# A change to a kernel

A Trainium2 kernel in Tile. Each change is traced through the code before it is run; then its result is given, and at the end why.

## The inputs

From the reference program:

~~~python
kernel_name = 'mk_seq_postln_d1_jaxref_r4_c9e7ab'
_drawn_inputs = setup_inputs
def setup_inputs(seed: int=0):
    np.random.seed(seed)
    _w = jnp.asarray
    def _L0_attn_setup():
        import jax, jax.numpy as jnp
        import numpy as np
        B, T, D_MODEL, D_STATE = (8, 512, 256, 64)
        key = jax.random.key(seed)
        ks = jax.random.split(key, 11)
        def lecun(k, shape):
            fan_in = shape[0]
            return jax.random.normal(k, shape, jnp.float32) / jnp.sqrt(jnp.float32(fan_in))
        return {'x': jax.random.normal(ks[0], (B, T, D_MODEL), jnp.float32), 'W_in': lecun(ks[1], (D_MODEL, D_STATE)), 'b_in': jnp.zeros((D_STATE,), jnp.float32), 'W_gate': lecun(ks[2], (D_MODEL, D_MODEL)), 'b_gate': jnp.zeros((D_MODEL,), jnp.float32), 'A': lecun(ks[3], (D_STATE, D_STATE)), 'Bm': lecun(ks[4], (D_STATE, D_STATE)), 'C': lecun(ks[5], (D_MODEL, D_STATE)), 'D': lecun(ks[6], (D_MODEL, D_STATE)), 'W_out': lecun(ks[7], (D_MODEL, D_MODEL)), 'b_out': jnp.zeros((D_MODEL,), jnp.float32)}
    _L0_attn_in = _L0_attn_setup()
    def _L0_ffn_setup():
        import jax, jax.numpy as jnp
        import numpy as np
        def _binarize(w):
            alpha = jax.lax.stop_gradient(jnp.mean(jnp.abs(w), axis=1, keepdims=True))
            bw = alpha * jnp.sign(w)
            return w + jax.lax.stop_gradient(bw - w)
        key = jax.random.key(seed)
        k1, k2, k3, k4, k5 = jax.random.split(key, 5)
        D, H = (256, 1024)
        x = jax.random.normal(k1, (64, 196, D), dtype=jnp.float32)
        w1 = jax.random.normal(k2, (H, D), dtype=jnp.float32) * 0.02
        b1 = jax.random.normal(k3, (H,), dtype=jnp.float32) * 0.02
        w2 = jax.random.normal(k4, (D, H), dtype=jnp.float32) * 0.02
        b2 = jax.random.normal(k5, (D,), dtype=jnp.float32) * 0.02
        return {'x': x, 'w1': w1, 'b1': b1, 'w2': w2, 'b2': b2}
    _L0_ffn_in = _L0_ffn_setup()
    _d = {'L0_attn_x': _L0_attn_in['x'], 'L0_attn_W_in': _L0_attn_in['W_in'], 'L0_attn_b_in': _L0_attn_in['b_in'], 'L0_attn_W_gate': _L0_attn_in['W_gate'], 'L0_attn_b_gate': _L0_attn_in['b_gate'], 'L0_attn_A': _L0_attn_in['A'], 'L0_attn_Bm': _L0_attn_in['Bm'], 'L0_attn_C': _L0_attn_in['C'], 'L0_attn_D': _L0_attn_in['D'], 'L0_attn_W_out': _L0_attn_in['W_out'], 'L0_attn_b_out': _L0_attn_in['b_out'], 'L0_ffn_w1': _L0_ffn_in['w1'], 'L0_ffn_b1': _L0_ffn_in['b1'], 'L0_ffn_w2': _L0_ffn_in['w2'], 'L0_ffn_b2': _L0_ffn_in['b2']}
    _x0 = _d['L0_attn_x']
    _d['L0_attn_x'] = jax.random.normal(jax.random.fold_in(jax.random.key(seed), 1), (2, 4096, 256), dtype=_x0.dtype)
    del _x0
    return _d
def setup_inputs(seed=0):
    import zlib
    import numpy as np
    out = dict(_drawn_inputs(seed))
    spreads = {'L0_attn_b_in': (0.0, 0.52), 'L0_attn_b_gate': (0.0, 0.727), 'L0_attn_b_out': (0.0, 0.1)}
    factors = {'L0_ffn_b1': 8.0, 'L0_ffn_b2': 2.923}
    for name, (base, spread) in spreads.items():
        noise = np.random.default_rng([zlib.crc32(name.encode()), seed]).standard_normal(out[name].shape)
        drawn = base * np.exp(spread * noise) if base else spread * noise
        out[name] = jnp.asarray(drawn.astype(out[name].dtype))
    for name, factor in factors.items():
        out[name] = (out[name] * factor).astype(out[name].dtype)
    return out
~~~

## The kernel

This version passes the check below.

~~~python
from contextlib import ExitStack
import concourse.bass as bass
import concourse.tile as tile
from concourse import mybir
from concourse._compat import with_exitstack
from concourse.masks import make_identity
FP = mybir.dt.float32
FR = mybir.dt.float32r
I32 = mybir.dt.int32
AF = mybir.ActivationFunctionType
ALU = mybir.AluOpType
AX = mybir.AxisListType
PSUM = bass.MemoryType.PSUM
P = 128
B, T, DM, S, H = 2, 4096, 256, 64, 1024
KD = DM // P
KH = H // P
SEG = 64
L = T // SEG
WARM = 48
N = 512
HN = N // 2
SPC = N // SEG
NC = L // SPC
TB = N // P
EPS = 1e-5
TOL = 2.0**-20
TGB = 10
XTB = 7
OB = 1
ROWS = (slice(0, S), slice(S, P))
@with_exitstack
def gated_recurrence_then_binary_ffn(
    ctx: ExitStack,
    tc: tile.TileContext,
    x: bass.AP,
    xT: bass.AP,
    W_in: bass.AP,
    b_in: bass.AP,
    W_gate: bass.AP,
    b_gate: bass.AP,
    AB: bass.AP,
    CD: bass.AP,
    W_out: bass.AP,
    b_out: bass.AP,
    w1: bass.AP,
    w1T: bass.AP,
    b1: bass.AP,
    w2T: bass.AP,
    b2: bass.AP,
    out: bass.AP,
):
    nc = tc.nc
    cp = ctx.enter_context(tc.tile_pool(name="const", bufs=1))
    xp = ctx.enter_context(tc.tile_pool(name="xin", bufs=2))
    wk = ctx.enter_context(tc.tile_pool(name="work", bufs=2))
    sm = ctx.enter_context(tc.tile_pool(name="small", bufs=4))
    p_s = ctx.enter_context(tc.tile_pool(name="p_s", bufs=1, space=PSUM))
    p_m = ctx.enter_context(tc.tile_pool(name="p_m", bufs=1, space=PSUM))
    p_1 = ctx.enter_context(tc.tile_pool(name="p_1", bufs=3, space=PSUM))
    p_2 = ctx.enter_context(tc.tile_pool(name="p_2", bufs=1, space=PSUM))
    st = [cp.tile([P, L + 1, SEG], FP, name=f"st{b}") for b in range(B)]
    h_of = [st[b][ROWS[b]] for b in range(B)]
    u_of = [st[b][ROWS[1 - b]] for b in range(B)]
    w_in = cp.tile([P, KD, S], FP, name="w_in")
    ab = cp.tile([P, B, S], FP, name="ab")
    cd = cp.tile([P, B, DM], FP, name="cd")
    w_gate = cp.tile([P, KD, DM], FP, name="w_gate")
    w_out = cp.tile([P, KD, DM], FP, name="w_out")
    sg1 = cp.tile([P, KD, H], FR, name="sg1")
    sg2 = cp.tile([P, KH, DM], FR, name="sg2")
    bin_c = cp.tile([P, 1], FP, name="bin_c")
    bg_c = cp.tile([P, KD], FP, name="bg_c")
    b1_c = cp.tile([P, KH], FP, name="b1_c")
    al1 = cp.tile([P, KH], FP, name="al1")
    al2 = wk.tile([P, 2, DM], FP, tag="y", name="al2", bufs=1)
    bo_r = cp.tile([P, DM], FP, name="bo_r")
    b2_r = cp.tile([P, DM], FP, name="b2_r")
    al2_r = cp.tile([P, DM], FP, name="al2_r")
    ident = cp.tile([P, P], FP, name="ident")
    ones = cp.tile([P, P], FP, name="ones")
    neg_half = cp.tile([P, TB], FP, name="neg_half")
    cnt = cp.tile([P, 2], FP, name="cnt")
    flag = cp.tile([1, 1], I32, name="flag")
    x_tiles = {}
    def load_xT(b, c):
        t = xp.tile([P, KD, N], FP, tag="xt", name=f"xt{b}_{c}", bufs=XTB)
        nc.sync.dma_start(out=t, in_=xT[b, c])
        x_tiles[b, c] = t
    u_order = [(i + (L - WARM) // SPC) % NC for i in range(NC)]
    nc.scalar.dma_start(out=w_in, in_=W_in)
    load_xT(0, u_order[0])
    load_xT(1, u_order[0])
    nc.scalar.dma_start(out=bin_c, in_=b_in)
    nc.scalar.dma_start(out=ab, in_=AB)
    nc.scalar.dma_start(out=bg_c, in_=b_gate)
    nc.scalar.dma_start(out=w_gate, in_=W_gate)
    for b in range(B):
        nc.gpsimd.memset(h_of[b][:, L - WARM, :], 0.0)
        nc.gpsimd.memset(h_of[b][:, 0, 0:1], 0.0)
    nc.gpsimd.memset(ones, 1.0)
    nc.gpsimd.memset(neg_half, -0.5)
    make_identity(nc, ident)
    nc.vector.tensor_scalar(bg_c, bg_c, 0.5, None, ALU.mult)
    def u_chunk(c):
        ps = p_1.tile([P, N], FP, tag="h", name=f"ps_u{c}")
        for k in range(KD):
            for i in range(2):
                for b in range(B):
                    nc.tensor.matmul(
                        ps[ROWS[1 - b], bass.ts(i, HN)],
                        w_in[:, k, :],
                        x_tiles[b, c][:, k, bass.ts(i, HN)],
                        start=k == 0 and i == 0,
                        stop=k == KD - 1,
                        skip_group_check=True,
                    )
                if k == KD - 1 and i == 1:
                    for b in range(B):
                        r = ROWS[1 - b]
                        nc.vector.tensor_scalar(
                            u_of[b][:, bass.ts(c, SPC), :].rearrange("p j k -> p (j k)"),
                            ps[r, :],
                            bin_c[r, :],
                            None,
                            ALU.add,
                        )
                yield
    p_h = p_s.tile([P, SEG], FP, name="ps_s")
    def steps(j):
        for b in range(B):
            nc.tensor.matmul(
                p_h[ROWS[b], :], ab[:, b, :], st[b][:, j, :], start=True, stop=True
            )
        for b in range(B):
            nc.scalar.activation(h_of[b][:, j + 1, :], p_h[ROWS[b], :], AF.Tanh)
    def first_states():
        for b in range(B):
            nc.scalar.copy(h_of[b][:, 0, 1:SEG], h_of[b][:, L, 0 : SEG - 1])
    def compare():
        d = cp.tile([P, SEG - 1], FP, name="d")
        for b in range(B):
            r = ROWS[b]
            nc.vector.tensor_sub(d[r, :], h_of[b][:, L, 0 : SEG - 1], h_of[b][:, 0, 1:SEG])
        nc.vector.tensor_mul(d, d, d)
        nc.vector.tensor_scalar(d, d, TOL * TOL, None, ALU.is_le)
        nc.vector.tensor_reduce(cnt[:, 0:1], d, AX.X, ALU.add)
        ps = p_1.tile([P, N], FP, tag="h", name="ps_cnt")
        nc.tensor.matmul(ps[0:1, 0:1], ones[:, 0:1], cnt[:, 0:1], start=True, stop=True)
        nc.vector.tensor_copy(flag, ps[0:1, 0:1])
    def load_weights():
        nc.sync.dma_start(out=cd, in_=CD)
        nc.sync.dma_start(out=w_out, in_=W_out)
        nc.sync.dma_start(out=bo_r, in_=b_out.partition_broadcast(P))
        nc.sync.dma_start(out=b2_r, in_=b2.partition_broadcast(P))
        nc.sync.dma_start(out=b1_c, in_=b1)
        nc.vector.tensor_scalar(w_out, w_out, 0.5, None, ALU.mult)
        nc.vector.tensor_scalar(bo_r, bo_r, 0.5, None, ALU.mult)
    def signs(dst, src, nm):
        for i in range(2):
            neg = wk.tile([P, N], FP, tag="o", name=f"neg{nm}_{i}", bufs=1)
            nc.vector.tensor_scalar(neg, src[:, bass.ts(i, N)], 0.0, None, ALU.is_lt)
            nc.vector.scalar_tensor_tensor(
                dst[:, bass.ts(i, N)], src[:, bass.ts(i, N)], 0.0, neg, ALU.is_gt, ALU.subtract
            )
    def load_w1(i):
        half = slice(i * KH // 2, (i + 1) * KH // 2)
        t = wk.tile([P, KH // 2, DM], FP, tag="h", name=f"w1n{i}")
        nc.sync.dma_start(out=t, in_=w1[:, half, :])
        nc.vector.tensor_reduce(al1[:, half], t, AX.X, ALU.add, apply_absolute_value=True)
        nc.vector.tensor_scalar(al1[:, half], al1[:, half], 1.0 / DM, None, ALU.mult)
        t = wk.tile([P, H], FP, tag="h", name=f"w1t{i}")
        nc.sync.dma_start(out=t, in_=w1T[:, i, :])
        signs(sg1[:, i, :], t, f"a{i}")
    def load_w2(i):
        half = slice(i * KH // 2, (i + 1) * KH // 2)
        t = wk.tile([P, KH // 2, DM], FP, tag="h", name=f"w2t{i}")
        nc.sync.dma_start(out=t, in_=w2T[:, half, :])
        nc.vector.tensor_reduce(
            al2[:, i, :], t.rearrange("p j d -> p d j"), AX.X, ALU.add, apply_absolute_value=True
        )
        signs(
            sg2[:, half, :].rearrange("p j d -> p (j d)"), t.rearrange("p j d -> p (j d)"), f"b{i}"
        )
    def mean_w2():
        ps = p_1.tile([P, N], FP, tag="h", name="ps_al2")
        for i in range(2):
            nc.tensor.matmul(ps[:, :DM], ones, al2[:, i, :], start=i == 0, stop=i == 1)
        nc.vector.tensor_scalar(al2_r, ps[:, :DM], 1.0 / H, None, ALU.mult)
        yield
    def stats(r, name, blocks=range(TB)):
        cut = slice(blocks[0], blocks[-1] + 1)
        bs = sm.tile([P, TB, 6], FP, tag="bs", name=f"bs_{name}")
        mv = sm.tile([P, TB, 2], FP, tag="mv", name=f"mv_{name}")
        rs = sm.tile([P, TB], FP, tag="rs", name=f"rs_{name}")
        for i in blocks:
            nc.vector.bn_stats(bs[:, i, :], r[:, i, :])
        for i in blocks:
            nc.vector.bn_aggr(mv[:, i, :], bs[:, i, :])
        nc.vector.tensor_scalar(rs[:, cut], mv[:, cut, 1], EPS, None, ALU.add)
        nc.gpsimd.tensor_tensor(rs[:, cut], rs[:, cut], neg_half[:, cut], ALU.pow)
        return mv, rs
    class Chunk:
        def __init__(self, b, c, name, at=lambda a, b, c: a[b, c], x_tile=None):
            self.b, self.c, self.nm, self.at, self.xt = b, c, name, at, x_tile
        def load_x(self):
            self.xt = xp.tile([P, KD, N], FP, tag="xt", name=f"xt_{self.nm}", bufs=XTB)
            nc.sync.dma_start(out=self.xt, in_=self.at(xT, self.b, self.c))
        def load(self):
            b, c, nm = self.b, self.c, self.nm
            self.hu = xp.tile([P, N], FP, tag="hu", name=f"hu{nm}", bufs=3)
            for r, src in (
                (ROWS[b], h_of[b][:, bass.ds(c * SPC + 1, SPC), :]),
                (ROWS[1 - b], u_of[b][:, bass.ds(c * SPC, SPC), :]),
            ):
                nc.sync.dma_start(out=self.hu[r, :], in_=src.rearrange("p j k -> p (j k)"))
            self.xn = xp.tile([P, TB, DM], FP, tag="xn", name=f"xn{nm}", bufs=4)
            nc.sync.dma_start(out=self.xn, in_=self.at(x, b, c))
            nc.gpsimd.tensor_tensor(
                self.xn, self.xn, bo_r.unsqueeze(1).to_broadcast([P, TB, DM]), ALU.add
            )
        def gate(self):
            self.t = wk.tile([P, KD, N], FP, tag="tg", name=f"tg{self.nm}", bufs=TGB)
            for m in range(KD):
                ps = p_1.tile([P, N], FP, tag="h", name=f"ps_g{self.nm}_{m}")
                for k in range(KD):
                    for i in range(2):
                        nc.tensor.matmul(
                            ps[:, bass.ts(i, HN)],
                            w_gate[:, k, bass.ts(m, P)],
                            self.xt[:, k, bass.ts(i, HN)],
                            start=k == 0 and i == 0,
                            stop=k == KD - 1,
                            skip_group_check=True,
                        )
                        if k == KD - 1 and i == 1:
                            nc.scalar.activation(
                                self.t[:, m, :], ps, AF.Tanh, bias=bg_c[:, m : m + 1], scale=0.5
                            )
                        yield
        def mix(self):
            nm, xt_ = self.nm, self.xt
            ps = p_m.tile([P, KD, N], FP, tag="m", name=f"ps_y{nm}")
            for m in range(KD):
                nc.tensor.matmul(
                    ps[:, m, :], cd[:, self.b, bass.ts(m, P)], self.hu, start=True, stop=True
                )
                if m < KD - 1:
                    yield
            d = wk.tile([P, KD, N], FP, tag="y", name=f"d{nm}", bufs=1)
            nc.vector.tensor_sub(d, ps, xt_)
            nc.vector.scalar_tensor_tensor(d, self.t, 1.0, d, ALU.add, ALU.mult)
            y = self.y = self.t
            nc.vector.scalar_tensor_tensor(y, xt_, 2.0, d, ALU.mult, ALU.add)
            yield
        def project(self, half):
            nm = self.nm
            if half == 0:
                self.ps_z = p_m.tile([P, TB, DM], FP, tag="m", name=f"ps_z{nm}")
            last = (half + 1) * TB // 2 - 1
            for i in range(half * TB // 2, last + 1):
                for k in range(KD):
                    nc.tensor.matmul(
                        self.ps_z[:, i, :],
                        self.y[:, k, bass.ts(i, P)],
                        w_out[:, k, :],
                        start=k == 0,
                        stop=k == KD - 1,
                    )
                if i < last:
                    yield
            if half == 1:
                x1 = self.x1 = self.xn
                nc.vector.scalar_tensor_tensor(x1, self.xn, 2.0, self.ps_z, ALU.mult, ALU.add)
                self.st1 = stats(x1, f"a{nm}")
            yield
        def norm(self):
            mv, rs = self.st1
            nm = sm.tile([P, TB], FP, tag="nm", name=f"nm_{self.nm}")
            nc.vector.scalar_tensor_tensor(nm, mv[:, :, 0], -1.0, rs, ALU.mult, ALU.mult)
            for i in range(TB):
                r = self.x1[:, i, :]
                nc.scalar.activation(r, r, AF.Identity, bias=nm[:, i : i + 1], scale=rs[:, i : i + 1])
            yield
        def turn(self):
            nm = self.nm
            ps = p_m.tile([P, KD, N], FP, tag="m", name=f"ps_t{nm}")
            for k in range(KD):
                for i in range(TB):
                    nc.tensor.transpose(
                        ps[:, k, bass.ts(i, P)], self.x1[:, i, bass.ts(k, P)], ident
                    )
            self.hi = wk.tile([P, KD, N], FR, tag="xhi", name=f"xhi{nm}")
            self.lo = wk.tile([P, KD, N], FR, tag="xlo", name=f"xlo{nm}")
            nc.scalar.copy(self.hi, ps)
            nc.vector.tensor_sub(self.lo, ps, self.hi.bitcast(FP))
            nc.gpsimd.tensor_tensor(
                self.x1, self.x1, b2_r.unsqueeze(1).to_broadcast([P, TB, DM]), ALU.add
            )
            self.h = {}
            yield
        def up(self, g):
            nm = f"{self.nm}_{g}"
            h = wk.tile([P, 2, N], FP, tag="h", name=f"h{nm}")
            for i in range(2):
                j = 2 * g + i
                ps = p_1.tile([P, N], FP, tag="h", name=f"ps_h{nm}_{i}")
                for n, (k, part) in enumerate((k, p) for k in range(KD) for p in (self.hi, self.lo)):
                    nc.tensor.matmul(
                        ps,
                        sg1[:, k, bass.ts(j, P)],
                        part[:, k, :],
                        start=n == 0,
                        stop=n == 2 * KD - 1,
                    )
                nc.scalar.activation(
                    h[:, i, :],
                    ps,
                    AF.Gelu,
                    bias=b1_c[:, j : j + 1],
                    scale=al1[:, j : j + 1],
                )
                if i == 0:
                    yield
            hi = wk.tile([P, 2, N], FR, tag="hhi", name=f"hhi{nm}", bufs=3)
            lo = wk.tile([P, 2, N], FR, tag="hlo", name=f"hlo{nm}", bufs=3)
            nc.scalar.copy(hi, h)
            nc.vector.tensor_sub(lo, h, hi.bitcast(FP))
            self.h[g] = hi, lo
            yield
        def down_part(self, j, tb):
            for part in self.h[j // 2]:
                nc.tensor.matmul(
                    self.ps_o[:, tb, :],
                    part[:, j % 2, bass.ts(tb, P)],
                    sg2[:, j, :],
                    start=j == 0 and part is self.h[j // 2][0] and tb % 2 == 0,
                    stop=j == KH - 1 and part is self.h[j // 2][1],
                    skip_group_check=True,
                )
        def scale(self, blocks=range(TB)):
            cut = slice(blocks[0], blocks[-1] + 1)
            self.o = wk.tile([P, TB, DM], FP, tag="o", name=f"o{self.nm}_{blocks[0]}", bufs=OB)
            row = al2_r.unsqueeze(1).to_broadcast([P, len(blocks), DM])
            nc.vector.tensor_tensor(self.o[:, cut, :], self.ps_o[:, cut, :], row, ALU.mult)
        def add(self, blocks=range(TB)):
            cut = slice(blocks[0], blocks[-1] + 1)
            nc.vector.tensor_add(self.x1[:, cut, :], self.x1[:, cut, :], self.o[:, cut, :])
            self.st2 = stats(self.x1, f"b{self.nm}_{blocks[0]}", blocks)
            yield
        def store(self, blocks=range(TB)):
            cut = slice(blocks[0], blocks[-1] + 1)
            mv, rs = self.st2
            for i in blocks:
                r = self.x1[:, i, :]
                nc.vector.tensor_scalar(
                    r, r, mv[:, i, 0:1], rs[:, i : i + 1], ALU.subtract, ALU.mult
                )
            nc.sync.dma_start(
                out=self.at(out, self.b, self.c)[:, cut, :], in_=self.x1[:, cut, :]
            )
            yield
        def down(self, g):
            nm = self.nm
            if g == 0:
                self.ps_o = p_2.tile([P, TB, DM], FP, tag="o", name=f"ps_o{nm}")
            for i in range(2):
                for tb in range(TB):
                    self.down_part(2 * g + i, tb)
                if i == 0:
                    yield
            if g == KH // 2 - 1:
                self.scale()
            yield
        def down_end(self):
            for tb in range(TB):
                one = range(tb, tb + 1)
                for j in range(KH // 2, KH):
                    self.down_part(j, tb)
                if tb > 0:
                    yield from self.store(range(tb - 1, tb))
                self.scale(one)
                yield from self.add(one)
            yield from self.store(one)
        def redo(self):
            self.load_x()
            self.load()
            for what, n in (("gate", 0), ("mix", 0), ("project", 2), ("norm", 0), ("turn", 0)):
                for args in [(i,) for i in range(n)] or [()]:
                    for _ in getattr(self, what)(*args):
                        pass
            for g in range(KH // 2):
                for what in (self.up, self.down):
                    for _ in what(g):
                        pass
            for what in (self.add, self.store):
                for _ in what():
                    pass
    ch = [Chunk(b, c, f"{b}_{c}") for c in range(NC) for b in range(B)]
    COST = {"u": 450, "gate": 430, "mix": 860, "project": 860, "turn": 430, "up": 860, "down": 860}
    plan = [("warm", j) for j in range(L - WARM, L)] + [("main", j) for j in range(L)]
    done = 0
    since = 0
    have_u = 0
    def next_steps():
        nonlocal done, since
        kind, j = plan[done]
        if kind == "main" and j == 0:
            first_states()
        steps(j)
        done += 1
        since = 0
    def emit(what, pieces, pace):
        nonlocal since
        for _ in pieces:
            since += COST.get(what, 0)
            if since >= pace and done < min(have_u, len(plan)):
                next_steps()
    def do(i, what, *args, pace=2800):
        if not 0 <= i < len(ch):
            return
        if what == "load":
            need = WARM + (ch[i].c + 1) * SPC
            while done < need:
                next_steps()
            ch[i].load()
        elif what == "load_x":
            ch[i].load_x()
        else:
            emit(what, getattr(ch[i], what)(*args), pace)
    ET = mybir.EngineType
    early = [i for c in u_order for i in (2 * c, 2 * c + 1) if c < NC - 3]
    with tc.manual_schedule(engines={ET.PE, ET.Activation, ET.DVE}):
        gates = iter([piece for i in early for piece in [i] * 8])
        gens = {}
        def gate_pieces(n):
            for _ in range(n):
                i = next(gates, None)
                if i is None:
                    return
                if i not in gens:
                    ch[i].xt = x_tiles[ch[i].b, ch[i].c]
                    gens[i] = ch[i].gate()
                next(gens[i], None)
                yield
        for n, c in enumerate(u_order):
            if n + 1 < NC:
                for b in range(B):
                    load_xT(b, u_order[n + 1])
            if n == 1:
                load_weights()
            if 2 <= n < 6:
                load_w1(n - 2) if n < 4 else load_w2(n - 4)
            emit("u", u_chunk(c), 400)
            have_u += SPC if n < NC - 2 else 0
            if n == NC - 2:
                have_u = WARM + SPC
            if n == NC - 1:
                have_u = len(plan)
            emit("gate", gate_pieces((8, 8, 8, 8, 8, 6, 2, 8)[n]), 400)
        do(0, "load", pace=400)
        do(1, "load", pace=400)
        emit("gate", gate_pieces(4), 400)
        emit("", mean_w2(), 400)
        do(0, "mix", pace=800)
        emit("gate", gate_pieces(6), 400)
        do(0, "project", 0, pace=800)
        do(0, "project", 1, pace=800)
        emit("gate", gate_pieces(4), 400)
        do(1, "mix", pace=800)
        emit("gate", gate_pieces(5), 400)
        do(0, "norm")
        emit("gate", gate_pieces(5), 400)
        do(0, "turn", pace=800)
        do(2, "load", pace=800)
        do(0, "up", 0)
        do(1, "project", 0, pace=800)
        do(1, "project", 1, pace=800)
        for c in range(len(ch)):
            do(c + 4, "load_x")
            if c:
                do(c, "up", 0)
            do(c - 1, "down", 2)
            do(c + 3, "load")
            do(c + 1, "norm")
            do(c + 2, "mix")
            do(c, "up", 1)
            do(c - 1, "down", 3)
            do(c + 1, "turn")
            do(c - 1, "add")
            if c < 6:
                do(c + 10, "load_x")
                do(c + 10, "gate")
            do(c, "up", 2)
            do(c - 1, "store")
            do(c, "down", 0)
            do(c + 2, "project", 0)
            do(c, "up", 3)
            do(c, "down", 1)
            do(c + 2, "project", 1)
        do(len(ch) - 1, "down_end")
        while done < len(plan):
            next_steps()
        compare()
    hs = [cp.tile([P, L + 1], FP, name=f"hs{b}") for b in range(B)]
    met = nc.values_load(flag, min_val=0, max_val=B * S * (SEG - 1))
    with tc.If(met < B * S * (SEG - 1)):
        for b in range(B):
            nc.vector.memset(hs[b][ROWS[b], L : L + 1], 0.0)
        with tc.For_i(0, SEG, 1) as k:
            for b in range(B):
                nc.vector.tensor_copy(hs[b][ROWS[b], 0:1], hs[b][ROWS[b], L : L + 1])
                nc.vector.tensor_copy(
                    hs[b][ROWS[1 - b], 0:L].unsqueeze(2), u_of[b][:, 0:L, bass.ds(k, 1)]
                )
            for j in range(L):
                for b in range(B):
                    nc.tensor.matmul(
                        p_h[ROWS[b], 0:1], ab[:, b, :], hs[b][:, j : j + 1], start=True, stop=True
                    )
                for b in range(B):
                    nc.scalar.activation(hs[b][ROWS[b], j + 1 : j + 2], p_h[ROWS[b], 0:1], AF.Tanh)
            for b in range(B):
                nc.vector.tensor_copy(
                    h_of[b][:, 1 : L + 1, bass.ds(k, 1)], hs[b][ROWS[b], 1 : L + 1].unsqueeze(2)
                )
        for b in range(B):
            with tc.For_i(0, NC, 1) as c:
                again = Chunk(b, c, f"{b}_s", lambda a, b, c: a[b, bass.ds(c, 1)].squeeze(0))
                again.redo()
def kernel(**inputs):
    import numpy as np
    import concourse.bacc as bacc
    from concourse.bass_utils import run_bass_kernel_spmd
    v = {k.removeprefix("L0_"): np.asarray(a) for k, a in inputs.items()}
    rows = lambda a, n: np.ascontiguousarray(a.reshape(n, P, -1).transpose(1, 0, 2))
    both = lambda a, b: np.stack([np.concatenate([a, b], 0), np.concatenate([b, a], 0)], 1)
    xs = v["attn_x"].reshape(B, SEG, L, DM).transpose(0, 2, 1, 3).reshape(B, NC, N, DM)
    arrays = {
        "x": xs.reshape(B, NC, TB, P, DM).transpose(0, 1, 3, 2, 4),
        "xT": xs.reshape(B, NC, N, KD, P).transpose(0, 1, 4, 3, 2),
        "W_in": rows(v["attn_W_in"], KD),
        "b_in": np.concatenate([v["attn_b_in"]] * 2).reshape(P, 1),
        "W_gate": rows(v["attn_W_gate"], KD),
        "b_gate": v["attn_b_gate"].reshape(KD, P).T,
        "AB": both(v["attn_A"], v["attn_Bm"]),
        "CD": both(v["attn_C"].T, v["attn_D"].T),
        "W_out": rows(v["attn_W_out"], KD),
        "b_out": v["attn_b_out"],
        "w1": rows(v["ffn_w1"], KH),
        "w1T": rows(v["ffn_w1"].T, KD),
        "b1": v["ffn_b1"].reshape(KH, P).T,
        "w2T": rows(v["ffn_w2"].T, KH),
        "b2": v["ffn_b2"],
    }
    arrays = {f"in_{k}": np.ascontiguousarray(a) for k, a in arrays.items()}
    nc = bacc.Bacc("TRN2", target_bir_lowering=False, num_devices=1)
    args = [
        nc.dram_tensor(k, a.shape, mybir.dt.from_np(a.dtype), kind="ExternalInput").ap()
        for k, a in arrays.items()
    ]
    args.append(nc.dram_tensor("out_y", (B, NC, P, TB, DM), FP, kind="ExternalOutput").ap())
    with tile.TileContext(nc) as tc:
        gated_recurrence_then_binary_ffn(tc, *args)
    r = run_bass_kernel_spmd(nc, [arrays], core_ids=[0])
    y = r.results[0]["out_y"].transpose(0, 1, 3, 2, 4).reshape(B, L, SEG, DM)
    return np.ascontiguousarray(y.transpose(0, 2, 1, 3).reshape(B, T, DM))
~~~

## The check

Each version is built for the chip and then run in the instruction-level simulator with its race detector on. The run must end, and the outputs must be finite and agree with the reference within bounds. A version can fail by a data race, a semaphore race, a deadlock, NaN or inf, wrong values, a read of memory that it has not written, or a refusal by the build. The simulator fills memory that was never written with NaN and refuses most reads of bytes that still belong to an earlier tile. Tile gives a tile its slot at its first write; tiles of one tag take their slots in the order in which the code first writes them, while other ready work may be reordered; a deadlock over slots is found when the kernel is built.

## Change 1, to the kernel above

~~~diff
--- before.py
+++ after.py
@@ -84,13 +84,16 @@
     flag = cp.tile([1, 1], I32, name="flag")
     x_tiles = {}
     def load_xT(b, c):
-        t = xp.tile([P, KD, N], FP, tag="xt", name=f"xt{b}_{c}", bufs=XTB)
-        nc.sync.dma_start(out=t, in_=xT[b, c])
-        x_tiles[b, c] = t
+        x_tiles[b, c] = xp.tile([P, KD, N], FP, tag="xt", name=f"xt{b}_{c}", bufs=XTB)
+        nc.sync.dma_start(out=x_tiles[b, c], in_=xT[b, c])
     u_order = [(i + (L - WARM) // SPC) % NC for i in range(NC)]
     nc.scalar.dma_start(out=w_in, in_=W_in)
-    load_xT(0, u_order[0])
-    load_xT(1, u_order[0])
+    for k in range(KD):
+        for b in range(B):
+            c = u_order[0]
+            if k == 0:
+                x_tiles[b, c] = xp.tile([P, KD, N], FP, tag="xt", name=f"xt{b}_{c}", bufs=XTB)
+            nc.sync.dma_start(out=x_tiles[b, c][:, k, :], in_=xT[b, c][:, k, :])
     nc.scalar.dma_start(out=bin_c, in_=b_in)
     nc.scalar.dma_start(out=ab, in_=AB)
     nc.scalar.dma_start(out=bg_c, in_=b_gate)
@@ -154,34 +157,49 @@
         nc.sync.dma_start(out=bo_r, in_=b_out.partition_broadcast(P))
         nc.sync.dma_start(out=b2_r, in_=b2.partition_broadcast(P))
         nc.sync.dma_start(out=b1_c, in_=b1)
+    def halve_weights():
         nc.vector.tensor_scalar(w_out, w_out, 0.5, None, ALU.mult)
         nc.vector.tensor_scalar(bo_r, bo_r, 0.5, None, ALU.mult)
     def signs(dst, src, nm):
         for i in range(2):
-            neg = wk.tile([P, N], FP, tag="o", name=f"neg{nm}_{i}", bufs=1)
+            neg = wk.tile([P, N], FP, tag="xlo", name=f"neg{nm}_{i}")
             nc.vector.tensor_scalar(neg, src[:, bass.ts(i, N)], 0.0, None, ALU.is_lt)
             nc.vector.scalar_tensor_tensor(
                 dst[:, bass.ts(i, N)], src[:, bass.ts(i, N)], 0.0, neg, ALU.is_gt, ALU.subtract
             )
-    def load_w1(i):
-        half = slice(i * KH // 2, (i + 1) * KH // 2)
-        t = wk.tile([P, KH // 2, DM], FP, tag="h", name=f"w1n{i}")
-        nc.sync.dma_start(out=t, in_=w1[:, half, :])
-        nc.vector.tensor_reduce(al1[:, half], t, AX.X, ALU.add, apply_absolute_value=True)
-        nc.vector.tensor_scalar(al1[:, half], al1[:, half], 1.0 / DM, None, ALU.mult)
-        t = wk.tile([P, H], FP, tag="h", name=f"w1t{i}")
-        nc.sync.dma_start(out=t, in_=w1T[:, i, :])
-        signs(sg1[:, i, :], t, f"a{i}")
-    def load_w2(i):
-        half = slice(i * KH // 2, (i + 1) * KH // 2)
-        t = wk.tile([P, KH // 2, DM], FP, tag="h", name=f"w2t{i}")
-        nc.sync.dma_start(out=t, in_=w2T[:, half, :])
-        nc.vector.tensor_reduce(
-            al2[:, i, :], t.rearrange("p j d -> p d j"), AX.X, ALU.add, apply_absolute_value=True
-        )
-        signs(
-            sg2[:, half, :].rearrange("p j d -> p (j d)"), t.rearrange("p j d -> p (j d)"), f"b{i}"
-        )
+    w_tiles = {}
+    def load_w(n):
+        half = bass.ts(n % 2, KH // 2)
+        if n < 2:
+            t = wk.tile([P, H], FP, tag="h", name=f"w1t{n}")
+            nc.sync.dma_start(out=t, in_=w1T[:, n, :])
+            t2 = wk.tile([P, KH // 2, DM], FP, tag="xhi", name=f"w1n{n}")
+            nc.sync.dma_start(out=t2, in_=w1[:, half, :])
+            w_tiles[n] = t, t2
+        else:
+            t = wk.tile([P, KH // 2, DM], FP, tag="h", name=f"w2t{n}")
+            nc.sync.dma_start(out=t, in_=w2T[:, half, :])
+            w_tiles[n] = t, None
+    def prepare_w(n):
+        half = bass.ts(n % 2, KH // 2)
+        t, t2 = w_tiles[n]
+        if n < 2:
+            nc.vector.tensor_reduce(al1[:, half], t2, AX.X, ALU.add, apply_absolute_value=True)
+            nc.vector.tensor_scalar(al1[:, half], al1[:, half], 1.0 / DM, None, ALU.mult)
+            signs(sg1[:, n, :], t, f"a{n}")
+        else:
+            nc.vector.tensor_reduce(
+                al2[:, n % 2, :],
+                t.rearrange("p j d -> p d j"),
+                AX.X,
+                ALU.add,
+                apply_absolute_value=True,
+            )
+            signs(
+                sg2[:, half, :].rearrange("p j d -> p (j d)"),
+                t.rearrange("p j d -> p (j d)"),
+                f"b{n}",
+            )
     def mean_w2():
         ps = p_1.tile([P, N], FP, tag="h", name="ps_al2")
         for i in range(2):
@@ -203,6 +221,7 @@
     class Chunk:
         def __init__(self, b, c, name, at=lambda a, b, c: a[b, c], x_tile=None):
             self.b, self.c, self.nm, self.at, self.xt = b, c, name, at, x_tile
+            self.borrow = False
         def load_x(self):
             self.xt = xp.tile([P, KD, N], FP, tag="xt", name=f"xt_{self.nm}", bufs=XTB)
             nc.sync.dma_start(out=self.xt, in_=self.at(xT, self.b, self.c))
@@ -220,7 +239,8 @@
                 self.xn, self.xn, bo_r.unsqueeze(1).to_broadcast([P, TB, DM]), ALU.add
             )
         def gate(self):
-            self.t = wk.tile([P, KD, N], FP, tag="tg", name=f"tg{self.nm}", bufs=TGB)
+            tag, bufs = ("hlo", 3) if self.borrow else ("tg", TGB)
+            self.t = wk.tile([P, KD, N], FP, tag=tag, name=f"tg{self.nm}", bufs=bufs)
             for m in range(KD):
                 ps = p_1.tile([P, N], FP, tag="h", name=f"ps_g{self.nm}_{m}")
                 for k in range(KD):
@@ -323,8 +343,12 @@
                 if i == 0:
                     yield
             hi = wk.tile([P, 2, N], FR, tag="hhi", name=f"hhi{nm}", bufs=3)
-            lo = wk.tile([P, 2, N], FR, tag="hlo", name=f"hlo{nm}", bufs=3)
             nc.scalar.copy(hi, h)
+            self.h[g] = h, hi
+            yield
+        def low(self, g):
+            h, hi = self.h[g]
+            lo = wk.tile([P, 2, N], FR, tag="hlo", name=f"hlo{self.nm}_{g}", bufs=3)
             nc.vector.tensor_sub(lo, h, hi.bitcast(FP))
             self.h[g] = hi, lo
             yield
@@ -348,9 +372,9 @@
             nc.vector.tensor_add(self.x1[:, cut, :], self.x1[:, cut, :], self.o[:, cut, :])
             self.st2 = stats(self.x1, f"b{self.nm}_{blocks[0]}", blocks)
             yield
-        def store(self, blocks=range(TB)):
+        def store(self, blocks=range(TB), of=None):
             cut = slice(blocks[0], blocks[-1] + 1)
-            mv, rs = self.st2
+            mv, rs = of or self.st2
             for i in blocks:
                 r = self.x1[:, i, :]
                 nc.vector.tensor_scalar(
@@ -377,10 +401,11 @@
                 one = range(tb, tb + 1)
                 for j in range(KH // 2, KH):
                     self.down_part(j, tb)
+                self.scale(one)
+                before = self.st2 if tb > 0 else None
+                yield from self.add(one)
                 if tb > 0:
-                    yield from self.store(range(tb - 1, tb))
-                self.scale(one)
-                yield from self.add(one)
+                    yield from self.store(range(tb - 1, tb), before)
             yield from self.store(one)
         def redo(self):
             self.load_x()
@@ -390,7 +415,7 @@
                     for _ in getattr(self, what)(*args):
                         pass
             for g in range(KH // 2):
-                for what in (self.up, self.down):
+                for what in (self.up, self.low, self.down):
                     for _ in what(g):
                         pass
             for what in (self.add, self.store):
@@ -403,20 +428,22 @@
     since = 0
     have_u = 0
     def next_steps():
-        nonlocal done, since
+        nonlocal done
         kind, j = plan[done]
         if kind == "main" and j == 0:
             first_states()
         steps(j)
         done += 1
-        since = 0
     def emit(what, pieces, pace):
         nonlocal since
         for _ in pieces:
             since += COST.get(what, 0)
-            if since >= pace and done < min(have_u, len(plan)):
-                next_steps()
+            if since >= pace:
+                since = min(since - pace, pace // 2)
+                if done < min(have_u, len(plan)):
+                    next_steps()
     def do(i, what, *args, pace=2800):
+        nonlocal since
         if not 0 <= i < len(ch):
             return
         if what == "load":
@@ -429,7 +456,8 @@
         else:
             emit(what, getattr(ch[i], what)(*args), pace)
     ET = mybir.EngineType
-    early = [i for c in u_order for i in (2 * c, 2 * c + 1) if c < NC - 3]
+    early = [2 * c + b for c in (2, 3, 4, 5, 0, 1) for b in range(B)]
+    ch[0].borrow = ch[1].borrow = True
     with tc.manual_schedule(engines={ET.PE, ET.Activation, ET.DVE}):
         gates = iter([piece for i in early for piece in [i] * 8])
         gens = {}
@@ -450,36 +478,41 @@
             if n == 1:
                 load_weights()
             if 2 <= n < 6:
-                load_w1(n - 2) if n < 4 else load_w2(n - 4)
-            emit("u", u_chunk(c), 400)
-            have_u += SPC if n < NC - 2 else 0
-            if n == NC - 2:
-                have_u = WARM + SPC
-            if n == NC - 1:
-                have_u = len(plan)
-            emit("gate", gate_pieces((8, 8, 8, 8, 8, 6, 2, 8)[n]), 400)
-        do(0, "load", pace=400)
-        do(1, "load", pace=400)
-        emit("gate", gate_pieces(4), 400)
+                load_w(n - 2)
+            emit("u", u_chunk(c), 730)
+            if n < NC - 2:
+                have_u += SPC
+            else:
+                have_u = WARM + SPC if n == NC - 2 else len(plan)
+            if n == 2:
+                halve_weights()
+            if 3 <= n < 7:
+                prepare_w(n - 3)
+            emit("gate", gate_pieces((10, 10, 10, 10, 10, 7, 7, 0)[n]), 730)
+        do(0, "load", pace=800)
+        do(1, "load", pace=800)
+        emit("gate", gate_pieces(8), 800)
         emit("", mean_w2(), 400)
         do(0, "mix", pace=800)
-        emit("gate", gate_pieces(6), 400)
+        emit("gate", gate_pieces(8), 800)
         do(0, "project", 0, pace=800)
         do(0, "project", 1, pace=800)
-        emit("gate", gate_pieces(4), 400)
+        emit("gate", gate_pieces(4), 800)
         do(1, "mix", pace=800)
-        emit("gate", gate_pieces(5), 400)
+        emit("gate", gate_pieces(6), 800)
         do(0, "norm")
-        emit("gate", gate_pieces(5), 400)
+        emit("gate", gate_pieces(6), 800)
         do(0, "turn", pace=800)
-        do(2, "load", pace=800)
         do(0, "up", 0)
-        do(1, "project", 0, pace=800)
-        do(1, "project", 1, pace=800)
+        do(1, "project", 0)
+        do(1, "project", 1)
+        do(0, "low", 0)
+        do(2, "load")
         for c in range(len(ch)):
             do(c + 4, "load_x")
             if c:
                 do(c, "up", 0)
+                do(c, "low", 0)
             do(c - 1, "down", 2)
             do(c + 3, "load")
             do(c + 1, "norm")
@@ -487,21 +520,24 @@
             do(c, "up", 1)
             do(c - 1, "down", 3)
             do(c + 1, "turn")
+            do(c, "low", 1)
             do(c - 1, "add")
-            if c < 6:
-                do(c + 10, "load_x")
-                do(c + 10, "gate")
+            if c < 4:
+                do(c + 12, "load_x")
+                do(c + 12, "gate")
             do(c, "up", 2)
+            do(c, "low", 2)
             do(c - 1, "store")
             do(c, "down", 0)
             do(c + 2, "project", 0)
             do(c, "up", 3)
             do(c, "down", 1)
+            do(c, "low", 3)
             do(c + 2, "project", 1)
+            if c == len(ch) - 4:
+                assert done == len(plan)
+                compare()
         do(len(ch) - 1, "down_end")
-        while done < len(plan):
-            next_steps()
-        compare()
     hs = [cp.tile([P, L + 1], FP, name=f"hs{b}") for b in range(B)]
     met = nc.values_load(flag, min_val=0, max_val=B * S * (SEG - 1))
     with tc.If(met < B * S * (SEG - 1)):
~~~

### Trace

1. Hunks in the diff's order.
 - `load_xT` stores its tile straight into `x_tiles`. The first two xT tiles (tag "xt", 7 slots) load in four half DMAs.
 - `halve_weights` is split from `load_weights`. `neg` moves from tag "o" to "xlo".
 - `load_w1`/`load_w2` become `load_w` (DMA; tags "h", "xhi") and `prepare_w` (DVE).
 - `Chunk.borrow` makes `gate` take its `t` from tag "hlo" (3 slots) instead of "tg" (10).
 - `up` is split into `up` and `low`; `store` takes `of`; `down_end` delays the store; `redo` adds `low`.
 - `emit` and `next_steps` change how `since` is counted.
 - `early` becomes chunks 4..11, 0, 1, 2, 3, with chunks 0 and 1 borrowing. Piece counts change; late gates become `c + 12` for `c < 4`; `compare()` moves to c == 12 behind an assert.

2. Split xT loads. KD=2, B=2: four DMAs write `[:, 0, :]` and `[:, 1, :]` of both tiles of chunk column 2. Together they cover each tile, and `u_chunk` reads only k slices that were written. The tiles are entered in the dictionary at k == 0. This closes.

3. Weights. `load_w` runs at n = 2..5 and `prepare_w` at n = 3..6, always one trip later, so `w_tiles[n]` exists. Tag "h" has two slots: w1t0 (n=2), w1t1 (n=3), w2t2 (n=4), w2t3 (n=5). The third needs `prepare_w(0)`, traced at n=3 before `load_w(2)`; the fourth needs `prepare_w(1)` at n=4. Tag "xhi" gets two tiles of 4*256*4 = 4096 bytes, the size of xhi itself. `neg` is 2048 bytes in a 4096-byte slot. `al2` halves: n % 2 gives 0 and 1 for n = 2, 3. `halve_weights` at n=2 follows the load at n=1. No fault.

4. Is `x_tiles` short of slots? 64 gate pieces fall in the u phase: cumulative 10, 20, 30, 40, 50, 57, 64, 64. Chunk 4 ends at piece 8 and chunk 11 at 64. At n=4 the loads of chunks 14 and 15 find live chunks 9, 10, 11, 12, 13: seven with the new ones, exactly XTB. At n=5, chunks 10, 11, 14, 15 plus 0, 1 make six. Nothing waits on a later piece.

5. `low` and tag "hlo". `down(c, 0)` and `down(c, 1)` come after low 0 and low 1; `down(c, 2)` and `down(c, 3)` run in the next trip, after low 2 and low 3. So `self.h[g]` is (hi, lo) at each reading. Live lo tiles at `low(c, 0)`: (c-1, 2), (c-1, 3), (c, 0), three for three slots. For the borrowing chunks, t0 and t1 are last read by `do(1, "project", 1)`, and `do(0, "low", 0)` stands after it. This place closes.

6. The assert. `plan` has 48 + 64 = 112 steps. At c=12, `do(c + 3, "load")` is chunk 15, with c=7 and need = 48 + 8*8 = 112, and the `while` loop runs to that. The assert holds, and `compare()` then reads a finished state.

7. `down_end`: `before = self.st2` holds the previous block's statistics, taken before `add` replaces them, and `store(range(tb-1, tb), before)` uses them. "bs"/"mv"/"rs" have four slots; two are live. Sound.

8. Tag "tg" with ten slots. Which tiles hold it when the loop begins? Pieces after the u phase: 8 + 8 + 4 + 6 + 6 = 32, so 64 + 32 = 96 = 12 chunks of 8. All twelve early gates are written before the loop. Chunks 0 and 1 took "hlo". Chunks 4..11, 2 and 3 took "tg": 8 + 2 = 10, every slot.

9. When is the first of them released? `y = self.y = self.t` in `mix`, and the last reader is `project(…, 1)`, through `self.y[:, k, bass.ts(i, P)]`. Before the loop only chunks 0 and 1 are projected, and those hold no "tg" slot. At c=0 the order is: `do(2, "mix")`, up(0,1), turn(1), low(0,1), then
 `if c < 4: do(c + 12, "load_x"); do(c + 12, "gate")`,
 then up(0,2), low(0,2), down(0,0), `do(c + 2, "project", 0)`, up(0,3), down(0,1), low(0,3), `do(c + 2, "project", 1)`.
 Chunk 12 does not borrow, so its `t` is an eleventh "tg" tile, while 2..11 are all still unread by their project. The earliest release is chunk 2's, at the end of this same trip. In the old code the late gate at c=0 was chunk 10, and chunks 0 and 1 had already given back "tg" slots.

10. Can the writer simply wait for that release? The first write to chunk 12's `t` is `nc.scalar.activation(self.t[:, m, :], ps, AF.Tanh, ...)` on ScalarE, inside `manual_schedule` over PE, Activation and DVE, so each of those engines keeps the written order. The release needs the PE matmuls of project(2, 1), placed after up(0,2). PE fills "h" of `p_1` (3 slots) with ps_g12_0, ps_g12_1 and up(0,2)'s first `ps`. The fourth tile, up(0,2)'s second `ps`, needs ps_g12_0 back, which only the waiting tanh reads. Apart from that, up(0,2)'s gelus queue behind the tanh; PE is inside `manual_schedule` too and keeps the written order, so PE cannot reach project(2, 1) by passing up(0,2).

11. Could another tile free the slot? Chunks 4..11 reach `mix` only at c = 2 and later, and 3 at c=1. None is ahead of the tanh on ScalarE. The cycle is: tanh of gate 12 waits for project(2, 1), which follows up(0,2) on PE, which waits for the tanh.

12. Weighing: the other places close. The slot cycle on "tg" depends on no timing, since ten tiles are live on every schedule and the engine orders are fixed. Builds of this kind find slot deadlocks while scheduling, so the forecast is a deadlock reported at build, at gate 12 in the trip c=0.

Verdict before the run: it deadlocks (chance of passing: 4 in 100).

### Result

The version deadlocked.

~~~text
DeadlockException: Deadlock detected!
Tile xn0_2_1123 (needed by I-1124, InstDMACopy from kernel.py::237) is waiting for a slot of tag 'xn' of pool 'xin' (bufs=4); all of that tag's slots are held by xn0_0_624, xn0_1_893, xn1_0_630, xn1_1_901.
Tile hu0_3_1638 (needed by I-1639, InstDMACopy from kernel.py::235) is waiting for a slot of tag 'hu' of pool 'xin' (bufs=3); all of that tag's slots are held by hu0_2_1120, hu1_1_898, hu1_2_1379.
Tile tg0_6_958 (needed by I-964, InstActivation from kernel.py::257) is waiting for a slot of tag 'tg' of pool 'work' (bufs=10); all of that tag's slots are held by tg0_1_749, tg0_2_141, tg0_3_235, tg0_4_361, tg0_5_460, tg1_1_793, tg1_2_174, tg1_3_293, tg1_4_427, tg1_5_525.
Tile ps_h0_0_2_1_982 (needed by I-983, InstMatmult from kernel.py::329) is waiting for a slot of tag 'h' of pool 'p_1' (bufs=3); all of that tag's slots are held by ps_g0_6_0_959, ps_g0_6_1_965, ps_h0_0_2_0_976.
Tile xt_1_7_1728 (needed by I-1729, InstDMACopy from kernel.py::227) is waiting for a slot of tag 'xt' of pool 'xin' (bufs=7); all of that tag's slots are held by xt1_1_534, xt_0_2_896, xt_0_3_1340, xt_0_7_1469, xt_1_2_1081, xt_1_3_1599, xt_1_6_1210.
If the tiles on a line above must be live at the same time, raise bufs= for their tag or give some of them another tag.
  line 599, in kernel: with tile.TileContext(nc) as tc:
~~~

## Trying a fix

Steps 8 to 11 found it: tg0_6_958 is gate 12, the ten "tg" holders are chunks 2 to 11, and ps_h0_0_2_1_982 shows "h" full. A repair must put gate 12 behind `do(c + 2, "project", 1)`, which frees a slot each trip without more memory.

~~~diff
--- before.py
+++ after.py
@@ -525,5 +525,4 @@
             if c < 4:
                 do(c + 12, "load_x")
-                do(c + 12, "gate")
             do(c, "up", 2)
             do(c, "low", 2)
@@ -535,4 +534,5 @@
             do(c, "low", 3)
             do(c + 2, "project", 1)
+            do(c + 12, "gate")
             if c == len(ch) - 4:
                 assert done == len(plan)
~~~

At c=0 chunks 3 to 11 hold nine "tg" slots once project(2, 1) ends, so chunk 12 makes ten; each trip to c=3 repeats that count. `do` ignores indices past 15. The early x load now lives until the trip's end, about five "xt" tiles of seven. Recurrence steps shift, but `load` still forces the needed count and 112 by c=12. A second hidden slot cycle remains the main risk, a small one. Chance of passing: 90 in 100.

The patched version passed the check.

The pass confirms that gate 12 and the later gates find a "tg" slot behind the projection, and that no second slot cycle was hidden; it does not prove each hunk alone, and the patched version was not run on a chip. The patch cures the fault for the check. It gives up the late gates' place in mid-trip, between add and up(c, 2). The move is not the only possible repair. The try's "about five" is too high: in the written order three "xt" tiles are live once `do(c + 12, "load_x")` is written, those of chunks c + 3, c + 4 and c + 12.

## Why change 1 failed

The rule comes from the code and the message: a tag whose slots are all live blocks the next first write, so the last use of at least one of those tiles must not depend on that write, through an engine's fixed order or through another tag's slots. Before the change, chunks 0 and 1 drew their `t` from "tg" and were projected before the loop, so the late gate at c = 0 found returned slots.

On a chip. The build stops while the instructions are being ordered, so no program exists and nothing reaches a chip.

The trace in hindsight. The forecast of a deadlock at gate 12 was right, and steps 8 to 10 decided it. Step 10 relied on `manual_schedule` keeping the written order on PE, Activation and DVE, which no printed line defines; the message fits it. Step 5 is loose in one point: `t0` is last read by `do(0, "project", 1)`, not by `do(1, "project", 1)`; that is earlier still, so its conclusion holds. The other places that the trace closed (weights, borrowing, the assert, `down_end`) stand unchanged in the patched version, so its pass supports them together in the simulator, without testing any one alone.

To carry over. When a change moves which tiles occupy a tag, count the tag's live tiles at each later first write. Where every slot is live, check that the last reader of one of them can run without that write; a reader written later is safe if nothing on its path waits for the write.
